# A change to a kernel

A Trainium2 kernel in raw Bass. Each change is traced through the code before it is run; then its result is given, and at the end why.

## The inputs

From the reference program:

~~~python
kernel_name = 'mk_gnn_preln_d2_gnn_r64_05f278'
~~~

The reference program's inputs, by name, type and shape:

~~~text
x: float32 [100000, 64]
src: int32 [50000]
dst: int32 [50000]
edge_type_8: int32 [50000]
L0_gnn_W0: float32 [64, 64]
L0_gnn_b0: float32 [64]
L0_gnn_W1: float32 [64, 64]
L0_gnn_b1: float32 [64]
L0_gnn_W2: float32 [64, 64]
L0_gnn_b2: float32 [64]
L1_gnn_rel_weight: float32 [8, 4, 64, 64]
L1_gnn_attn_vec: float32 [8, 4, 64]
L1_gnn_rel_emb: float32 [8, 64]
~~~

## The kernel

This version passes the check below. Parts that the changes do not touch are left out, as marked.

~~~python
from contextlib import ExitStack
import numpy as np
import concourse.bass as bass
from concourse import mybir
F32 = mybir.dt.float32
BF16 = mybir.dt.bfloat16
I32 = mybir.dt.int32
ALU = mybir.AluOpType
ACT = mybir.ActivationFunctionType
AX = mybir.AxisListType
P = 128
N, E, D, R, H = 100000, 50000, 64, 8, 4
C = 8
EC = -(-E // P)
SC = -(-(EC + 1) // C) * C
assert SC == EC + 1
NCH = SC // C
SLOTS = P * SC
ROWS = SLOTS + N
XW = D + 4
# ... lines 21 to 24 left out
assert 4 * LOOPS + 2 == ND and LASTP * C == N - (ND - 1) * NB
OUTSIDE = float(1 << 23)
MW = H * D + 2 * H
# ... lines 28 to 34 stand in the diff
            return ctx.enter_context(nc.sbuf_tensor(name, shape, dt))
        def psum(name, shape, dt=F32):
            return ctx.enter_context(nc.psum_tensor(name, shape, dt))
        def sem(name):
            return ctx.enter_context(nc.semaphore(name))
# ... lines 40 to 44 left out
        x1slot = dram("x1slot", (SLOTS, D))
        hsrc = dram("hsrc", (SLOTS, D))
        ident = sb("ident", [P, P])
        identb = sb("identb", [P, P], BF16)
# ... lines 49 to 51 left out
        carrym = sb("carrym", [P, P])
# ... lines 53 to 69 left out
        cont = sb("cont", [P, SC])
        ends = sb("ends", [P, SC])
        head = sb("head", [P, SC])
        headend = sb("headend", [P, SC])
# ... lines 74 to 84 left out
        headsum = sb("headsum", [P, MW])
        hpart = sb("hpart", [P, MW])
        idxr = sb("idxr", [P, 2, C], I32)
        datar = sb("datar", [P, 2, C, 4])
        rows = sb("rows", [P, 2, C, XW])
        rows64 = rows[:].rearrange("p v c f -> p (v c f)")[:, 0:2 * C * D].rearrange("p (v c f) -> p v c f", v=2, f=D)
        xd = sb("xd", [P, 4, C, XW])
        lns = sb("lns", [P, 2, 2 * C, 1])
        lnc = sb("lnc", [P, 2, 2 * C, D])
        lnq = sb("lnq", [P, 2, 2 * C, D])
# ... lines 95 to 100 left out
        o1, o2, ox, o3 = (outs[:, n, :, :, :] for n in range(4))
        selfr = sb("selfr", [P, 2, C, XW])
        agg = sb("agg", [P, C, D])
        last = sb("last", [P, D])
        prod = sb("prod", [P, C, MW])
        dsrc = sb("dsrc", [P, C])
        small = sb("small", [P, 12, SC])
# ... lines 108 to 111 left out
        score = sb("score", [P, SC, H])
        dots = sb("dots", [P, 2, SC, H])
        smax = sb("smax", [P, SC, H])
        ex4 = sb("ex4", [P, SC, H])
        edge = sb("edge", [P, H])
        masks = sb("masks", [P, 4, C * P], BF16)
        pairsel = sb("pairsel", [R, 4, P], BF16)
        xm = sb("xm", [P, C, 4 * P])
        twice = dots[:].rearrange("p a c h -> p (a c h)")[:, 0:4 * C * D].rearrange("p (v c f) -> p v c f", v=2, f=2 * D)
        ohT = smax[0:R, :, :].rearrange("p c h -> p (c h)")[:, 0:C * P // 2].bitcast(BF16)
# ... lines 122 to 131 stand in the diff
        s_pad = sem("pads_set")
        s_padv = sem("attention_pad_set")
        s_nodes = sem("nodes_copied")
        s_prep = sem("prep_step")
        s_prepdiag = sem("prep_operand_ready")
        s_prepact = sem("prep_sqrt")
        s_preppe = sem("prep_product")
        s_idx = sem("index_arrays_ready")
        s_turn, s_turn_sp, s_turn_dve = sem("pool_turn"), sem("sp_turn"), sem("dve_turn")
        s_idxr = sem("indices_staged")
        s_rows = [sem(f"rows_gathered{s}") for s in range(2)]
        s_xst = [sem(f"xslot_stored{s}") for s in range(2)]
        s_map = [sem(f"map_scattered{s}") for s in range(2)]
        sems_dense = {}
        for name in ("xc1", "sq1", "var1", "std1", "h0", "h0t_ps", "h0t", "z1", "h1t", "z2", "h2t", "z3",
                     "h3t", "b1", "b2", "b3", "o1", "o2", "x1", "xc2", "sq2", "var2", "std2", "o3", "step"):
            sems_dense[name] = sem("dense_" + name)
        s_xd = [sem(f"dense_x_loaded{u}") for u in range(4)]
        s_dst = [sem(f"dense_stored{v}") for v in range(2)]
        sems_layer = {}
        for name in ("xc1", "sq1", "var1", "std1", "used", "z", "t_ps", "t", "mm", "relu", "back", "u", "xc2", "sq2",
                     "var2", "std2", "o3", "step", "chain_end", "carry"):
            sems_layer[name] = sem("layer_" + name)
        s_self = [sem(f"self_rows_loaded{s}") for s in range(2)]
        s_ust = [sem(f"slots_stored{s}") for s in range(2)]
        s_map_used = sem("row_numbers_made")
        s_loc = [sem(f"attention_rows_loaded{s}") for s in range(2)]
        s_hst = [sem(f"hsrc_stored{s}") for s in range(2)]
        s_out = [sem(f"out_scattered{s}") for s in range(2)]
        sa = {}
# ... lines 162 to 170 stand in the diff
            return v if width is None else v[:, :, 0:width]
        def dense_view(t, first):
            return t[first:first + (ND - 1) * NB, :].rearrange("(k p r) f -> k p r f", p=P, r=C)
        def dense_last(t, first):
            return t[first + (ND - 1) * NB:first + N, :].rearrange("(p r) f -> p r f", r=C)
        def dense_at(t, first, k):
# ... lines 177 to 182 stand in the diff
            def __call__(self, ins):
                self.n += 1
                ins.then_inc(self.semaphore, 1)
                self.eng.wait_ge(self.semaphore, self.base + self.n)
            def restart(self, base):
                self.base, self.n = base, 0
        def bc(ap, shape):
            return ap.broadcast_to(shape)
# ... lines 191 to 244 left out
        def attention_sp(sp):
# ... lines 246 to 252 left out
            def store(i, s):
                t = (NCH - 1) - (2 * i + s)
                sp.wait_ge(s_rows[s], (used(4, i, s) + 1) * (16 * C))
                sp.sem_inc(s_turn_sp, 1)
                sp.dma_start(slots_view(hsrc)[:, bass.ds(t * C, C), :], rows64[:, s, :, :]).then_inc(s_hst[s], 16)
# ... lines 258 to 265 left out
            load(i + 1, 0)
            store(i, 1)
            store(i + 1, 0)
# ... lines 269 to 290 stand in the diff
            def free(i, s):
                if isinstance(i, int) and i == 0:
                    return [(sems_layer["used"], 3 * NCH)]
                return [(sa["used"], 2 * i + s - 1), (s_hst[s], 16 * i)]
# ... lines 295 to 300 stand in the diff
                    pool.wait_ge(s_out[s], i * (16 * C))
                stage(idx_out, k, s)
                pool.wait_ge(sm["o"], k + 1)
                pool.wait_ge(s_idxr, 7 * NCH + k + 1)
                pool.sem_inc(s_turn, 1)
                for c in range(C):
                    pool.indirect_dma_start(out=out[:, :],
# ... lines 308 to 318 stand in the diff
        def score_dve(dve):
            link = Steps(dve, sa["step"])
            PER = C + 5
            def turn(i, s, k):
                t = (NCH - 1) - k
                cols = bass.ds(t * C, C)
                first = isinstance(k, int) and k == 0
                g = rows64[:, s, :, :]
                own = selfr[:, s, :, 0:D]
                dve.wait_ge(s_loc[s], 16 * (i + 1))
                dve.sem_inc(s_turn_dve, 1)
# ... lines 330 to 462 left out
            def turn(i, s, k):
                act.wait_ge(s_rows[s], (used(4, i, s) + 1) * (16 * C))
                nc.scalar.activation(lnq[:, 0, 0:C, :], rows64[:, s, :, :], ACT.Square)
                act.wait_ge(sa["chain"], k + 1)
                nc.scalar.activation(lnq[:, 0, C:2 * C, :], hdb[:], ACT.Square).then_inc(sa["sq"], 1)
                act.wait_ge(sa["ps_t"], k + 1)
                nc.scalar.copy(hT[:, 0, :], bank[0][:])
                nc.scalar.copy(hT[:, 1, :], bank[1][:]).then_inc(sa["t"], 1)
# ... lines 471 to 490 left out
        def score_pe(pe):
            def turn(i, s, k):
# ... lines 493 to 498 left out
                for q in range(4):
                    ins = nc.tensor.transpose(bank[1][:, q * P:(q + 1) * P],
# ... lines 501 to 505 left out
                for a in range(2):
                    for q in range(4):
                        ins = nc.tensor.matmul(bank[2][:, 256 * a + 64 * q:256 * a + 64 * q + 64],
                                               hT[:, a, q * P:(q + 1) * P], avblk[:], start=True, stop=True)
                ins.then_inc(sa["dots"], 1)
            pe.wait_ge(sa["seed"], 1)
            nc.tensor.matmul(bank[5][:, 0:D], carryt[:], last[:], start=True, stop=True).then_inc(sa["seed_ps"], 1)
            turn(0, 0, 0)
            turn(0, 1, 1)
            with pe.Fori(1, NCH // 2) as i:
                turn(i, 0, 2 * i)
                turn(i, 1, 2 * i + 1)
            turn(NCH // 2, 0, NCH - 1)
# ... lines 519 to 552 stand in the diff
                        pe.wait_ge(sm["rawsb"], (t - 1) * 4 + c // 2 + 1)
                    for q in range(4):
                        ins = nc.tensor.matmul(bank[4 + c // 2][:, 256 * (c % 2):256 * (c % 2) + 256],
# ... lines 556 to 755 stand in the diff
                .then_inc(s_nodes, 16)
            sp.wait_ge(s_pad, 5)
# ... lines 758 to 877 left out
        def layer_dve(dve, L):
            sl = sems_layer
            link = Steps(dve, sl["step"])
            LX = (C + 1 + 4 if L > 0 else C + 1 + 4 + 2 + 6)
            LY = (0, 0, 2)[L]
# ... lines 883 to 929 left out
                    nc.vector.tensor_copy(last[:], agg[:, C - 2, :]).then_inc(sl["chain_end"], 1)
# ... lines 931 to 971 left out
            def step(i, s, last_chunk=False):
                t = 2 * i + s
                link.restart(base + first + t * per)
                if s == 0:
                    x_part(i, 1, last_chunk=last_chunk)
                else:
                    x_part(i + 1, 0, last_chunk=last_chunk)
                assert link.n == (lastn if last_chunk else xs), (L, link.n, xs, lastn)
                y_part(i, s)
# ... lines 981 to 1065 left out
            link = Steps(dve, sems_dense["step"])
# ... lines 1067 to 1072 left out
                nc.vector.tensor_copy(o1[:, v, :, :], bank[2][:].rearrange("p (c f) -> p c f", f=D)).then_inc(sd["o1"], 1)
# ... lines 1074 to 1163 left out
            def step(i, u):
                k = 4 * i + u
                not_last = not (isinstance(k, int) and k == ND - 1)
                if not_last:
                    acts_a(k + 1)
                acts_c(k, u, i)
                if not_last:
                    acts_b(k + 1)
                store(k, u)
                if not (isinstance(k, int) and k + 4 >= ND):
                    load(i + 1, u)
# ... lines 1175 to 1301 left out
~~~

## The check

Each version is built for the chip and then run in the instruction-level simulator with its race detector on. The run must end, and the outputs must be finite and agree with the reference within bounds. A version can fail by a data race, a semaphore race, a deadlock, NaN or inf, wrong values, a read of memory that it has not written, or a refusal by the build. The simulator fills memory that was never written with NaN and refuses most reads of bytes that still belong to an earlier tile.

## Change 1, to the kernel above

~~~diff
--- before.py
+++ after.py
@@ -28,7 +28,7 @@
 CURV, MIN_NORM, EPS = 0.01, 1e-10, 1e-6
 MAXNORM = (1.0 - 1e-5) / 0.1
 SQ_FLOOR = 1e-19
-CHAIN = 1
+HEADSTEPS = 8
 def build(nc, x, src, dst, etype, w, b, rel_weight, attn_vec, out):
     with ExitStack() as ctx:
         def sb(name, shape, dt=F32):
@@ -122,10 +122,21 @@
         ohc = smax[:, :, :].rearrange("p c h -> p (c h)")[:, C * P // 2:C * P // 2 + C * R // 2].bitcast(BF16)
         rawsb = hT[:].rearrange("p a b -> p (a b)").rearrange("p (c f) -> p c f", f=H * D)
         sqb = outs[:, 2:4, :, :, :].rearrange("p n v c f -> p (n v c f)").rearrange("p (c f) -> p c f", f=H * D)
-        aggm = xd[:].rearrange("p v c f -> p (v c f)")[:, 0:C * MW].rearrange("p (c f) -> p c f", f=MW)
-        lastm = lnq[:, 1, :, :].rearrange("p c f -> p (c f)")[:, 0:MW]
-        k4 = lnc[:, 1, :, :].rearrange("p c f -> p (c f)")[:, 0:12 * C * H].rearrange("p (n c h) -> p n c h", c=C, h=H)
-        k1 = sb("k1", [P, 6, C])
+        sqa = lnq[:].rearrange("p v c f -> p (v c f)").rearrange("p (c f) -> p c f", f=H * D)
+        aggs = [xd[:].rearrange("p v c f -> p (v c f)")[:, 0:C * MW].rearrange("p (c f) -> p c f", f=MW),
+                small[:].rearrange("p n c -> p (n c)")[:, 4 * SC:4 * SC + C * MW].rearrange("p (c f) -> p c f", f=MW)]
+        headpart = rows[:].rearrange("p v c f -> p (v c f)")[:, 0:C // 2 * MW].rearrange("p (c f) -> p c f", f=MW)
+        upd, updsq = lnc[:, 0, 0:C, :], lnc[:, 1, 0:C, :]
+        scratch = score[:].rearrange("p c h -> p (c h)")
+        CH = C * H
+        def part(first, n):
+            return scratch[:, first:first + n]
+        squares, norms = part(0, 2 * CH + C), part(2 * CH + C, 2 * CH + C)
+        tanh_in, tanh_out = part(4 * CH + 2 * C, CH + C), part(5 * CH + 3 * C, CH + C)
+        logs = part(6 * CH + 4 * C, 3 * CH)
+        ka = [part((9 + n) * CH + 4 * C, CH) for n in range(6)]
+        kb = [part((15 + n) * CH + 4 * C, CH) for n in range(8)]
+        kc = [part((23 + n) * CH + 4 * C, C) for n in range(4)]
         bank = [psum(f"bank{i}", [P, 512]) for i in range(8)]
         s_const = sem("constants_made")
         s_in = sem("inputs_loaded")
@@ -162,9 +173,12 @@
         for name in ("step", "bulk", "chain", "hd", "sq", "ps_t", "t", "dots", "used", "seed", "seed_ps", "bulk_pe",
                      "bulk_op", "bulk_act", "bulk_ln"):
             sa[name] = sem("score_" + name)
+        s_src = [sem(f"message_sources_loaded{s}") for s in range(2)]
+        s_x1 = [sem(f"message_x1_loaded{s}") for s in range(2)]
         sm = {}
-        for name in ("step", "ohc", "oh_ps", "oh", "mask_ps", "mask", "hst", "xm", "raw", "rawsb", "n2", "norm", "tanh", "agg", "aggsq", "N2",
-                     "Nn", "lnt", "n2sum", "N2sum", "tanh_in", "ln", "upd", "updsq", "u2", "un", "ut", "uth", "o", "chain_end", "carry"):
+        for name in ("step", "ohc", "oh_ps", "oh", "mask_ps", "mask", "sources", "xm", "raw", "rawsb", "squares", "log",
+                     "norms", "tanh_in", "tanh", "ln", "scaled", "agg", "aggsq", "upd", "updsq", "head", "headstep",
+                     "o", "chain_end", "carry"):
             sm[name] = sem("msg_" + name)
         def slots_view(t, width=None):
             v = t[0:SLOTS, :].rearrange("(p j) f -> p j f", j=SC)
@@ -177,6 +191,17 @@
             if isinstance(k, int) and k == ND - 1:
                 return dense_last(t, first)
             return dense_view(t, first)[bass.ds(k, 1)].rearrange("k p r f -> (k p) r f")
+        class Marks:
+            def __init__(self, eng, semaphore):
+                self.eng, self.semaphore, self.base, self.n = eng, semaphore, 0, 0
+            def __call__(self, ins):
+                self.n += 1
+                ins.then_inc(self.semaphore, 1)
+                return self.n
+            def wait(self, mark):
+                self.eng.wait_ge(self.semaphore, self.base + mark)
+            def restart(self, base):
+                self.base, self.n = base, 0
         class Steps:
             def __init__(self, eng, semaphore):
                 self.eng, self.semaphore, self.base, self.n = eng, semaphore, 0, 0
@@ -269,22 +294,34 @@
             for s in range(2):
                 sp.wait_ge(s_hst[s], 16 * (NCH // 2 + 1 - s))
             sp.wait_ge(sa["bulk_act"], 5)
-            def load_message(i, s):
+            def load_sources(i, s):
+                t = 2 * i + s
+                if not (isinstance(t, int) and t < 2):
+                    sp.wait_ge(sm["sources"], 2 * t - 2)
+                    sp.sem_inc(s_turn_sp, 1)
+                for half in range(2):
+                    sp.dma_start(twice[:, s, :, D * half:D * half + D], slots_view(hsrc)[:, bass.ds(t * C, C), :]) \
+                        .then_inc(s_src[s], 16)
+            def load_x1(i, s):
                 t = 2 * i + s
                 if not (isinstance(t, int) and t < 2):
                     sp.wait_ge(sm["o"], t - 1)
-                for half in range(2):
-                    sp.dma_start(twice[:, s, :, D * half:D * half + D], slots_view(hsrc)[:, bass.ds(t * C, C), :]) \
-                        .then_inc(s_loc[s], 16)
-                sp.dma_start(selfr[:, s, :, 0:D], slots_view(x1slot)[:, bass.ds(t * C, C), :]).then_inc(s_loc[s], 16)
-            load_message(0, 0)
-            load_message(0, 1)
-            with sp.Fori(1, NCH // 2) as i:
-                load_message(i, 0)
-                load_message(i, 1)
-            load_message(NCH // 2, 0)
-        def rows_loaded(i, s):
-            return 16 * (NCH // 2 + 1 - s) + 48 * (i + 1)
+                    sp.sem_inc(s_turn_sp, 1)
+                sp.dma_start(selfr[:, s, :, 0:D], slots_view(x1slot)[:, bass.ds(t * C, C), :]).then_inc(s_x1[s], 16)
+            load_sources(0, 0)
+            load_sources(0, 1)
+            load_x1(0, 0)
+            load_x1(0, 1)
+            load_sources(1, 0)
+            load_sources(1, 1)
+            with sp.Fori(1, NCH // 2 - 1) as i:
+                for s in range(2):
+                    load_x1(i, s)
+                    load_sources(i + 1, s)
+            load_x1(NCH // 2 - 1, 0)
+            load_sources(NCH // 2, 0)
+            load_x1(NCH // 2 - 1, 1)
+            load_x1(NCH // 2, 0)
         def attention_pool(pool, gather_pass, stage):
             for s in range(2):
                 pool.wait_ge(s_ust[s], dmas(2, NCH // 2 + 1 - s, s))
@@ -295,6 +332,28 @@
             gather_pass(4, row_of_src, table[3], D, ROWS - 1, free, reverse=True, ring=rows64)
             for s in range(2):
                 pool.wait_ge(s_rows[s], used(5, 0, s) * (16 * C))
+            def head_parts(t, s, m=C):
+                if m == C:
+                    pool.wait_ge(sm["agg"], t + 1)
+                else:
+                    pool.wait_ge(sm["chain_end"], 1)
+                pool.sem_inc(s_turn, 1)
+                for half in range(2):
+                    n = min(C // 2, m - half * C // 2)
+                    count = HEADSTEPS * t + half * HEADSTEPS // 2
+                    def then(ins, k):
+                        ins.then_inc(sm["headstep"], 1)
+                        pool.wait_ge(sm["headstep"], count + k)
+                        pool.sem_inc(s_turn, 1)
+                    hb = headend[:, bass.ds(t * C + half * (C // 2), n)].rearrange("p (c k) -> p c k", k=1)
+                    then(nc.gpsimd.tensor_tensor(headpart[:, 0:n, :], aggs[s][:, half * (C // 2):half * (C // 2) + n, :],
+                                                 hb.broadcast_to([P, n, MW]), ALU.mult), 1)
+                    then(nc.gpsimd.tensor_tensor(headpart[:, 0:n - 2, :], headpart[:, 0:n - 2, :], headpart[:, 2:n, :],
+                                                 ALU.add), 2)
+                    then(nc.gpsimd.tensor_tensor(headpart[:, 0, :], headpart[:, 0, :], headpart[:, 1, :], ALU.add), 3)
+                    ins = nc.gpsimd.tensor_tensor(headsum[:], headsum[:], headpart[:, 0, :], ALU.add)
+                    then(ins, 4)
+                nc.gpsimd.sem_inc(sm["head"], 1)
             def scatter(i, s):
                 k = 2 * i + s
                 if not (isinstance(i, int) and i == 0):
@@ -308,11 +367,19 @@
                                             out_offset=bass.IndirectOffsetOnAxis(ap=idxr[:, s, c:c + 1], axis=0),
                                             in_=o1[:, s, c, :], in_offset=None, bounds_check=N - 1,
                                             oob_is_err=False).then_inc(s_out[s], 16)
+            head_parts(0, 0)
+            head_parts(1, 1)
+            head_parts(2, 0)
             scatter(0, 0)
+            head_parts(3, 1)
             scatter(0, 1)
-            with pool.Fori(1, NCH // 2) as i:
-                scatter(i, 0)
-                scatter(i, 1)
+            with pool.Fori(2, NCH // 2) as i:
+                for s in range(2):
+                    head_parts(2 * i + s, s)
+                    scatter(i - 1, s)
+            head_parts(NCH - 1, 0, m=C - 1)
+            scatter(NCH // 2 - 1, 0)
+            scatter(NCH // 2 - 1, 1)
             scatter(NCH // 2, 0)
             for s in range(2):
                 pool.wait_ge(s_out[s], (NCH // 2 + 1 - s) * 16 * C)
@@ -519,34 +586,35 @@
             for n in range(2 * H):
                 pe.wait_ge(sa["bulk_op"], 4 + n + 1)
                 nc.tensor.matmul(bank[5][:, 0:P], ones[:], diag[:], start=True, stop=True).then_inc(sa["bulk_pe"], 1)
+        MASKS = 8
         def message_pe(pe):
-            def mask(t):
-                first = isinstance(t, int) and t == 0
-                if not first:
-                    pe.wait_ge(sm["mask"], 8 * t)
+            def one_hots(t):
+                if not (isinstance(t, int) and t == 0):
+                    pe.wait_ge(sm["mask"], MASKS * t)
                 pe.wait_ge(sm["ohc"], t + 1)
                 bk = bank[2][:].bitcast(BF16)
                 for c in range(C):
-                    ins = nc.tensor.transpose(bk[0:R, c * P:(c + 1) * P],
-                                              ohc[:, c * R:(c + 1) * R], identb[:])
+                    ins = nc.tensor.transpose(bk[0:R, c * P:(c + 1) * P], ohc[:, c * R:(c + 1) * R], identb[:])
                 ins.then_inc(sm["oh_ps"], 1)
-                pe.wait_ge(sm["oh"], t + 1)
-                for n in range(8):
-                    q, half = n // 2, n % 2
-                    if n >= 2:
-                        pe.wait_ge(sm["mask"], 8 * t + n - 1)
-                    nc.tensor.matmul(bank[2 + half][:], pairsel[:, q, :], ohT[:, 512 * half:512 * half + 512],
-                                     start=True, stop=True).then_inc(sm["mask_ps"], 1)
+            def mask(t, n):
+                half, q = n // 4, n % 4
+                if n == 0:
+                    pe.wait_ge(sm["oh"], t + 1)
+                if n >= 2:
+                    pe.wait_ge(sm["mask"], MASKS * t + n - 1)
+                nc.tensor.matmul(bank[2 + n % 2][:], pairsel[:, q, :], ohT[:, 512 * half:512 * half + 512],
+                                 start=True, stop=True).then_inc(sm["mask_ps"], 1)
             def sources(i, s):
                 t = 2 * i + s
-                pe.wait_ge(s_loc[s], rows_loaded(i, s))
+                pe.wait_ge(s_src[s], 32 * (i + 1))
+                if not (isinstance(t, int) and t == 0):
+                    pe.wait_ge(sm["xm"], t * C)
                 for c in range(C):
-                    n = t * C + c
-                    if not (isinstance(n, int) and n < 2):
-                        pe.wait_ge(sm["xm"], n - 1)
-                    two = twice[:, s, c, :]
-                    nc.tensor.transpose(bank[c % 2][:, 0:P], two, ident[:]).then_inc(sm["hst"], 1)
-            def products(t):
+                    ins = nc.tensor.transpose(bank[c // 4][:, c % 4 * P:(c % 4 + 1) * P], twice[:, s, c, :], ident[:])
+                    if c % 4 == 3:
+                        ins.then_inc(sm["sources"], 1)
+            def chunk(i, s, last_mask=False, last_chunk=False):
+                t = 2 * i + s
                 for c in range(C):
                     pe.wait_ge(sm["xm"], t * C + c + 1)
                     if c % 2 == 0 and not (isinstance(t, int) and t == 0):
@@ -556,200 +624,308 @@
                                                xm[:, c, q * P:(q + 1) * P], relw[:, q, :], start=(q == 0), stop=(q == 3))
                     if c % 2 == 1:
                         ins.then_inc(sm["raw"], 1)
+                    if last_chunk:
+                        continue
+                    if c == 1:
+                        one_hots(t + 1)
+                    if c == 6:
+                        sources(i + s, 1 - s)
+                    for n in {2: (0, 1), 4: (2, 3), 5: (4, 5), 6: (6,), 7: (7,)}.get(c, ()):
+                        mask(t + 1, n)
             pe.wait_ge(sa["bulk_act"], 5)
             pe.wait_ge(sa["used"], NCH)
-            mask(0)
+            one_hots(0)
+            for n in range(MASKS):
+                mask(0, n)
             sources(0, 0)
-            mask(1)
-            products(0)
-            def step(i, s):
-                t = 2 * i + s
-                sources(i + s, 1 - s)
-                products(t + 1)
-                if not (isinstance(t, int) and t + 2 >= NCH):
-                    mask(t + 2)
-            step(0, 0)
-            step(0, 1)
-            with pe.Fori(1, NCH // 2 - 1) as i:
-                step(i, 0)
-                step(i, 1)
-            step(NCH // 2 - 1, 0)
-            step(NCH // 2 - 1, 1)
+            chunk(0, 0)
+            chunk(0, 1)
+            with pe.Fori(1, NCH // 2) as i:
+                chunk(i, 0)
+                chunk(i, 1)
+            chunk(NCH // 2, 0, last_chunk=True)
             pe.wait_ge(sm["chain_end"], 1)
-            nc.tensor.matmul(bank[0][:, 0:MW], carrym[:], lastm[:], start=True, stop=True).then_inc(sm["carry"], 1)
+            nc.tensor.matmul(bank[0][:, 0:MW], carrym[:], aggs[0][:, C - 2, :], start=True, stop=True) \
+                .then_inc(sm["carry"], 1)
         def message_act(act):
-            def masks_out(t):
+            def one_hots_in(t):
                 nc.scalar.copy(ohc.rearrange("p (c r) -> p c r", r=R), onehot[:, bass.ds(t * C, C), :]).then_inc(sm["ohc"], 1)
+            def one_hots_out(t):
                 act.wait_ge(sm["oh_ps"], t + 1)
                 nc.scalar.copy(ohT, bank[2][:].bitcast(BF16)[0:R, :]).then_inc(sm["oh"], 1)
-                if not (isinstance(t, int) and t == 0):
+            def mask_out(t, n):
+                half, q = n // 4, n % 4
+                if n == 0 and not (isinstance(t, int) and t == 0):
                     act.wait_ge(sm["xm"], t * C)
-                for n in range(8):
-                    q, half = n // 2, n % 2
-                    act.wait_ge(sm["mask_ps"], 8 * t + n + 1)
-                    nc.scalar.copy(masks[:, q, 512 * half:512 * half + 512], bank[2 + half][:]).then_inc(sm["mask"], 1)
-            def raw_out(t):
-                for m in range(4):
-                    act.wait_ge(sm["raw"], t * 4 + m + 1)
-                    if m == 0 and not (isinstance(t, int) and t == 0):
-                        act.wait_ge(sm["agg"], t)
-                        act.wait_ge(sm["N2"], t)
-                    bk = bank[4 + m][:].rearrange("p (c f) -> p c f", f=H * D)
-                    nc.scalar.activation(sqb[:, 2 * m:2 * m + 2, :], bk, ACT.Square)
-                    nc.scalar.copy(rawsb[:, 2 * m:2 * m + 2, :], bk).then_inc(sm["rawsb"], 1)
-            def root(wait, done, src_, dst_, t):
-                act.wait_ge(sm[wait], t + 1)
-                nc.scalar.activation(dst_, src_, ACT.Ln).then_inc(sm[done], 1)
-                act.wait_ge(sm[done], 2 * t + 1)
-                nc.scalar.activation(dst_, dst_, ACT.Exp, scale=0.5).then_inc(sm[done], 1)
-            def post(t):
-                root("n2", "norm", k4[:, 0, :, :], k4[:, 1, :, :], t)
+                act.wait_ge(sm["mask_ps"], MASKS * t + n + 1)
+                nc.scalar.copy(masks[:, q, 512 * half:512 * half + 512], bank[2 + n % 2][:]).then_inc(sm["mask"], 1)
+            def raw_out(t, m):
+                act.wait_ge(sm["raw"], t * 4 + m + 1)
+                if m == 0 and not (isinstance(t, int) and t == 0):
+                    act.wait_ge(sm["scaled"], t)
+                bk = bank[4 + m][:].rearrange("p (c f) -> p c f", f=H * D)
+                nc.scalar.activation(sqb[:, 2 * m:2 * m + 2, :], bk, ACT.Square)
+                nc.scalar.copy(rawsb[:, 2 * m:2 * m + 2, :], bk).then_inc(sm["rawsb"], 1)
+            def turn(t, stages="AB", ahead=2):
+                if ahead == 2:
+                    one_hots_in(t + 2)
+                act.wait_ge(sm["squares"], t + 1)
+                nc.scalar.activation(squares, squares, ACT.Ln).then_inc(sm["log"], 1)
+                act.wait_ge(sm["log"], t + 1)
+                nc.scalar.activation(norms, squares, ACT.Exp, scale=0.5).then_inc(sm["norms"], 1)
+                if ahead == 2:
+                    one_hots_out(t + 2)
                 act.wait_ge(sm["tanh_in"], t + 1)
-                nc.scalar.activation(k4[:, 2, :, :], k4[:, 3, :, :], ACT.Tanh).then_inc(sm["tanh"], 1)
-                act.wait_ge(sm["agg"], t + 1)
-                nc.scalar.activation(sqb[:], aggm[:, :, 0:H * D], ACT.Square).then_inc(sm["aggsq"], 1)
-                root("N2", "Nn", k4[:, 0, :, :], k4[:, 1, :, :], t)
-                act.wait_ge(sm["lnt"], t + 1)
-                nc.scalar.activation(k4[:, 4, :, :], k4[:, 3, :, :], ACT.Ln, bias=1.0, scale=1.0)
-                nc.scalar.activation(k4[:, 5, :, :], k4[:, 3, :, :], ACT.Ln, bias=1.0, scale=-1.0).then_inc(sm["ln"], 1)
-                act.wait_ge(sm["upd"], t + 1)
-                nc.scalar.activation(lnq[:, 0, 0:C, :], lnc[:, 0, 0:C, :], ACT.Square).then_inc(sm["updsq"], 1)
-                root("u2", "un", k1[:, 0, :], k1[:, 1, :], t)
-                act.wait_ge(sm["ut"], t + 1)
-                nc.scalar.activation(k1[:, 3, :], k1[:, 2, :], ACT.Tanh).then_inc(sm["uth"], 1)
-            masks_out(0)
-            masks_out(1)
-            raw_out(0)
-            def step(t):
-                post(t)
-                if not (isinstance(t, int) and t + 2 >= NCH):
-                    masks_out(t + 2)
-                if not (isinstance(t, int) and t + 1 >= NCH):
-                    raw_out(t + 1)
-            with act.Fori(0, NCH - 2) as t:
-                step(t)
-            step(NCH - 2)
-            step(NCH - 1)
+                nc.scalar.activation(tanh_out, tanh_in, ACT.Tanh).then_inc(sm["tanh"], 1)
+                nc.scalar.activation(logs[:, CH:2 * CH], logs[:, 0:CH], ACT.Ln, bias=1.0, scale=1.0)
+                nc.scalar.activation(logs[:, 2 * CH:3 * CH], logs[:, 0:CH], ACT.Ln, bias=1.0, scale=-1.0) \
+                    .then_inc(sm["ln"], 1)
+                if ahead == 2:
+                    for n in range(4):
+                        mask_out(t + 2, n)
+                if ahead >= 1:
+                    raw_out(t + 1, 0)
+                    raw_out(t + 1, 1)
+                if ahead == 2:
+                    mask_out(t + 2, 4)
+                    mask_out(t + 2, 5)
+                if "A" in stages:
+                    act.wait_ge(sm["agg"], t + 1)
+                    nc.scalar.activation(sqa, aggs_now(t)[:, :, 0:H * D], ACT.Square).then_inc(sm["aggsq"], 1)
+                if ahead >= 1:
+                    raw_out(t + 1, 2)
+                if ahead == 2:
+                    mask_out(t + 2, 6)
+                if ahead >= 1:
+                    raw_out(t + 1, 3)
+                if ahead == 2:
+                    mask_out(t + 2, 7)
+                if "B" in stages:
+                    act.wait_ge(sm["upd"], t)
+                    nc.scalar.activation(updsq, upd, ACT.Square).then_inc(sm["updsq"], 1)
+            slot = [0]
+            def aggs_now(t):
+                return aggs[slot[0]]
+            def turn_in(s, t, **how):
+                slot[0] = s
+                turn(t, **how)
+            for t in range(2):
+                one_hots_in(t)
+                one_hots_out(t)
+                for n in range(6):
+                    mask_out(t, n)
+                    if t == 1 and n == 3:
+                        raw_out(0, 0)
+                        raw_out(0, 1)
+                if t == 1:
+                    raw_out(0, 2)
+                mask_out(t, 6)
+                if t == 1:
+                    raw_out(0, 3)
+                mask_out(t, 7)
+            turn_in(0, 0, stages="A")
+            turn_in(1, 1)
+            with act.Fori(1, NCH // 2 - 1) as i:
+                turn_in(0, 2 * i)
+                turn_in(1, 2 * i + 1)
+            turn_in(0, NCH - 3)
+            turn_in(1, NCH - 2, ahead=1)
+            turn_in(0, NCH - 1, ahead=0)
+            turn_in(1, NCH, stages="B", ahead=0)
+            turn_in(0, NCH + 1, stages="", ahead=0)
         def message_dve(dve):
-            link = Steps(dve, sm["step"])
-            def masked(t):
-                for c in range(C):
-                    n = t * C + c
-                    dve.wait_ge(sm["hst"], n + 1)
-                    dve.wait_ge(sm["mask"], 8 * t + 8)
-                    if c == 0 and not (isinstance(t, int) and t == 0):
-                        dve.wait_ge(sm["raw"], t * 4)
-                    nc.vector.tensor_tensor(xm[:, c, :].rearrange("p (q e) -> p q e", q=4),
-                                            bc(bank[c % 2][:, 0:P].rearrange("p (k e) -> p k e", k=1), [P, 4, P]),
-                                            masks[:, :, c * P:(c + 1) * P], ALU.mult).then_inc(sm["xm"], 1)
-            def q4(n):
-                return k4[:, n, :, :]
+            done = Marks(dve, sm["step"])
+            def masked(t, c):
+                if c % 4 == 0:
+                    dve.wait_ge(sm["sources"], 2 * t + c // 4 + 1)
+                    dve.wait_ge(sm["mask"], MASKS * t + c + 4)
+                if c % 2 == 0 and not (isinstance(t, int) and t == 0):
+                    dve.wait_ge(sm["raw"], (t - 1) * 4 + c // 2 + 1)
+                nc.vector.tensor_tensor(xm[:, c, :].rearrange("p (q e) -> p q e", q=4),
+                                        bc(bank[c // 4][:, c % 4 * P:(c % 4 + 1) * P].rearrange("p (k e) -> p k e", k=1), [P, 4, P]),
+                                        masks[:, :, c * P:(c + 1) * P], ALU.mult).then_inc(sm["xm"], 1)
+            def heads(v):
+                return v.rearrange("p (c h) -> p c h", h=H)
+            def over_features(v):
+                return bc(v.rearrange("p (c h k) -> p c h k", h=H, k=1), [P, C, H, D])
+            def by_head(buf):
+                return buf[:, :, 0:H * D].rearrange("p c (h o) -> p c h o", o=D)
             def factor(t):
                 return bc(small[:, 3, bass.ds(t * C, C)].rearrange("p (c k) -> p c k", k=1), [P, C, H])
-            def post(i, s, t, first=False, last_chunk=False):
-                ext = ex4[:, bass.ds(t * C, C), :]
-                dve.wait_ge(sm["rawsb"], t * 4 + 4)
-                nc.vector.tensor_reduce(q4(6).rearrange("p c h -> p (c h)"), sqb[:].rearrange("p c (h o) -> p (c h) o", o=D),
-                                        AX.X, ALU.add).then_inc(sm["n2sum"], 1)
-                dve.wait_ge(sm["n2sum"], t + 1)
-                nc.vector.tensor_scalar(q4(0), q4(6), SQ_FLOOR, None, ALU.max).then_inc(sm["n2"], 1)
-                dve.wait_ge(sm["norm"], 2 * t + 2)
-                link(nc.vector.tensor_tensor(q4(3), q4(1), factor(t), ALU.mult))
-                nc.vector.tensor_scalar(q4(3), q4(3), MIN_NORM, CURV ** 0.5, ALU.max, ALU.mult).then_inc(sm["tanh_in"], 1)
+            V = nc.vector
+            sqA, sqC, sqB = squares[:, 0:CH], squares[:, CH:CH + C], squares[:, CH + C:]
+            nA, nC, nB = norms[:, 0:CH], norms[:, CH:CH + C], norms[:, CH + C:]
+            tA, tC = tanh_in[:, 0:CH], tanh_in[:, CH:CH + C]
+            thA, thC = tanh_out[:, 0:CH], tanh_out[:, CH:CH + C]
+            def turn(i, s, t, stages="ABC", ahead=True, first=False, last_chunk=False):
+                A, B, Cc = ("A" in stages), ("B" in stages), ("C" in stages)
+                mine, other = aggs[s], aggs[1 - s]
+                if ahead:
+                    for c in range(3):
+                        masked(t + 1, c)
+                if A:
+                    dve.wait_ge(sm["rawsb"], t * 4 + 4)
+                    m = done(V.tensor_reduce(ka[0], sqb.rearrange("p c (h o) -> p (c h) o", o=D), AX.X, ALU.add))
+                    done.wait(m)
+                    V.tensor_scalar(sqA, ka[0], SQ_FLOOR, None, ALU.max).then_inc(sm["squares"], 1)
+                else:
+                    dve.sem_inc(sm["squares"], 1)
+                if B:
+                    wsum, esum = other[:, :, H * D:H * D + H], other[:, :, H * D + H:MW]
+                    b1 = done(V.scalar_tensor_tensor(heads(kb[0]), esum, EPS, wsum, ALU.mult, ALU.add))
+                if ahead:
+                    masked(t + 1, 3)
+                if B:
+                    done.wait(b1)
+                    b1 = done(V.tensor_scalar(kb[0], kb[0], 1e-30, None, ALU.max))
+                if ahead:
+                    masked(t + 1, 4)
+                if B:
+                    done.wait(b1)
+                    b1 = done(V.reciprocal(kb[1], kb[0]))
+                if ahead:
+                    masked(t + 1, 5)
+                dve.wait_ge(sm["norms"], t + 1)
+                if A:
+                    a1 = done(V.tensor_tensor(heads(ka[0]), heads(nA), factor(t), ALU.mult))
+                if B:
+                    done.wait(b1)
+                    b1 = done(V.tensor_tensor(kb[2], nB, kb[1], ALU.mult))
+                if Cc:
+                    ins = V.tensor_scalar(tC, nC, MIN_NORM, CURV ** 0.5, ALU.max, ALU.mult)
+                if A:
+                    done.wait(a1)
+                    ins = V.tensor_scalar(tA, ka[0], MIN_NORM, CURV ** 0.5, ALU.max, ALU.mult)
+                if B:
+                    done.wait(b1)
+                    b1 = done(V.tensor_scalar(kb[2], kb[2], MIN_NORM, None, ALU.max))
+                    done.wait(b1)
+                    b1 = done(V.reciprocal(kb[3], kb[2]))
+                    done.wait(b1)
+                    b1 = done(V.tensor_scalar(kb[3], kb[3], MAXNORM, 1.0, ALU.mult, ALU.min))
+                    done.wait(b1)
+                    b1 = done(V.tensor_tensor(kb[2], kb[2], kb[3], ALU.mult))
+                    done.wait(b1)
+                    b1 = done(V.tensor_scalar(kb[2], kb[2], CURV ** 0.5, MIN_NORM, ALU.mult, ALU.max))
+                    done.wait(b1)
+                    ins = V.tensor_scalar(logs[:, 0:CH], kb[2], 1.0 - 1e-5, None, ALU.min)
+                ins.then_inc(sm["tanh_in"], 1)
+                if ahead:
+                    masked(t + 1, 6)
+                dve.wait_ge(sm["tanh_in"], t + 1)
+                if Cc:
+                    c1 = done(V.reciprocal(kc[0], tC))
+                if B:
+                    b1 = done(V.reciprocal(kb[4], logs[:, 0:CH]))
+                    b2 = done(V.tensor_tensor(kb[5], kb[1], kb[3], ALU.mult))
+                if ahead:
+                    masked(t + 1, 7)
                 dve.wait_ge(sm["tanh"], t + 1)
-                link(nc.vector.tensor_tensor(q4(4), q4(2), q4(2), ALU.mult))
-                link(nc.vector.tensor_scalar(q4(4), q4(4), -1.0, 1.0, ALU.mult, ALU.add))
-                link(nc.vector.tensor_scalar(q4(4), q4(4), EPS, None, ALU.add))
-                link(nc.vector.tensor_tensor(q4(4), q4(4), q4(3), ALU.mult))
-                link(nc.vector.reciprocal(q4(5), q4(4)))
-                link(nc.vector.scalar_tensor_tensor(q4(5), q4(5), 2.0, ext, ALU.mult, ALU.mult))
-                nc.vector.tensor_tensor(prod[:, :, H * D:H * D + H], q4(5), q4(3), ALU.mult)
-                nc.vector.tensor_copy(prod[:, :, H * D + H:MW], ext)
-                link(nc.vector.tensor_tensor(q4(6), q4(5), q4(2), ALU.mult))
-                link(nc.vector.tensor_tensor(q4(6), q4(6), factor(t), ALU.mult))
-                link(nc.vector.tensor_tensor(prod[:, :, 0:H * D].rearrange("p c (h o) -> p c h o", o=D),
-                                             rawsb[:].rearrange("p c (h o) -> p c h o", o=D),
-                                             bc(q4(6).rearrange("p c (h k) -> p c h k", k=1), [P, C, H, D]), ALU.mult))
-                m = C - 1 if last_chunk else C
-                for c in range(m):
-                    if c == 0 and first:
-                        link(nc.vector.tensor_copy(aggm[:, 0, :], prod[:, 0, :]))
-                        continue
-                    before = lastm[:] if c == 0 else aggm[:, c - 1, :]
-                    link(nc.vector.scalar_tensor_tensor(aggm[:, c, :], before, cont[:, bass.ds(t * C + c, 1)], prod[:, c, :],
-                                                        ALU.mult, ALU.add))
-                hb = headend[:, bass.ds(t * C, m)].rearrange("p (c k) -> p c k", k=1)
-                link(nc.vector.tensor_tensor(prod[:, 0:m, :], aggm[:, 0:m, :], bc(hb, [P, m, MW]), ALU.mult))
-                target = headsum if first else hpart
-                link(nc.vector.tensor_reduce(target[:], prod[:, 0:m, :].rearrange("p c f -> p f c"), AX.X, ALU.add))
-                if not first:
-                    link(nc.vector.tensor_tensor(headsum[:], headsum[:], hpart[:], ALU.add))
-                if last_chunk:
-                    nc.vector.tensor_copy(lastm[:], aggm[:, C - 2, :]).then_inc(sm["chain_end"], 1)
-                    dve.wait_ge(sm["carry"], 1)
-                    nc.vector.tensor_tensor(aggm[:, C - 1, :], headsum[:], bank[0][:, 0:MW], ALU.add).then_inc(sm["agg"], 1)
-                else:
-                    nc.vector.tensor_copy(lastm[:], aggm[:, C - 1, :]).then_inc(sm["agg"], 1)
-                dve.wait_ge(sm["aggsq"], t + 1)
-                nc.vector.tensor_reduce(q4(6).rearrange("p c h -> p (c h)"), sqb[:].rearrange("p c (h o) -> p (c h) o", o=D),
-                                        AX.X, ALU.add).then_inc(sm["N2sum"], 1)
-                dve.wait_ge(sm["N2sum"], t + 1)
-                nc.vector.tensor_scalar(q4(0), q4(6), SQ_FLOOR, None, ALU.max).then_inc(sm["N2"], 1)
-                wsum, esum = aggm[:, :, H * D:H * D + H], aggm[:, :, H * D + H:MW]
-                link(nc.vector.scalar_tensor_tensor(q4(7), esum, EPS, wsum, ALU.mult, ALU.add))
-                link(nc.vector.tensor_scalar(q4(7), q4(7), 1e-30, None, ALU.max))
-                link(nc.vector.reciprocal(q4(8), q4(7)))
-                dve.wait_ge(sm["Nn"], 2 * t + 2)
-                link(nc.vector.tensor_tensor(q4(9), q4(1), q4(8), ALU.mult))
-                link(nc.vector.tensor_scalar(q4(9), q4(9), MIN_NORM, None, ALU.max))
-                link(nc.vector.reciprocal(q4(10), q4(9)))
-                link(nc.vector.tensor_scalar(q4(10), q4(10), MAXNORM, 1.0, ALU.mult, ALU.min))
-                link(nc.vector.tensor_tensor(q4(9), q4(9), q4(10), ALU.mult))
-                link(nc.vector.tensor_scalar(q4(9), q4(9), CURV ** 0.5, MIN_NORM, ALU.mult, ALU.max))
-                nc.vector.tensor_scalar(q4(3), q4(9), 1.0 - 1e-5, None, ALU.min).then_inc(sm["lnt"], 1)
-                dve.wait_ge(sm["ln"], t + 1)
-                link(nc.vector.tensor_tensor(q4(4), q4(4), q4(5), ALU.subtract))
-                link(nc.vector.reciprocal(q4(5), q4(3)))
-                link(nc.vector.scalar_tensor_tensor(q4(4), q4(4), 0.5 / H, q4(5), ALU.mult, ALU.mult))
-                link(nc.vector.tensor_tensor(q4(4), q4(4), q4(8), ALU.mult))
-                link(nc.vector.tensor_tensor(q4(4), q4(4), q4(10), ALU.mult))
-                link(nc.vector.tensor_tensor(prod[:, :, 0:H * D].rearrange("p c (h o) -> p c h o", o=D),
-                                             aggm[:, :, 0:H * D].rearrange("p c (h o) -> p c h o", o=D),
-                                             bc(q4(4).rearrange("p c (h k) -> p c h k", k=1), [P, C, H, D]), ALU.mult))
-                nc.vector.tensor_reduce(lnc[:, 0, 0:C, :], prod[:, :, 0:H * D].rearrange("p c (h o) -> p c o h", o=D), AX.X,
-                                        ALU.add).then_inc(sm["upd"], 1)
-                dve.wait_ge(sm["updsq"], t + 1)
-                link(nc.vector.tensor_reduce(k1[:, 4, :], lnq[:, 0, 0:C, :], AX.X, ALU.add))
-                nc.vector.tensor_scalar(k1[:, 0, :], k1[:, 4, :], SQ_FLOOR, None, ALU.max).then_inc(sm["u2"], 1)
-                dve.wait_ge(sm["un"], 2 * t + 2)
-                nc.vector.tensor_scalar(k1[:, 2, :], k1[:, 1, :], MIN_NORM, CURV ** 0.5, ALU.max, ALU.mult).then_inc(sm["ut"], 1)
-                dve.wait_ge(sm["uth"], t + 1)
-                link(nc.vector.reciprocal(k1[:, 4, :], k1[:, 2, :]))
-                link(nc.vector.tensor_tensor(k1[:, 5, :], k1[:, 4, :], k1[:, 3, :], ALU.mult))
-                fb = bc(k1[:, 5, :].rearrange("p (c k) -> p c k", k=1), [P, C, D])
-                link(nc.vector.tensor_tensor(lnc[:, 0, 0:C, :], lnc[:, 0, 0:C, :], fb, ALU.mult))
-                dve.wait_ge(s_loc[s], rows_loaded(i, s))
-                if not (isinstance(i, int) and i == 0):
-                    dve.wait_ge(s_out[s], i * (16 * C))
-                nc.vector.tensor_tensor(o1[:, s, :, :], lnc[:, 0, 0:C, :], selfr[:, s, :, 0:D], ALU.add).then_inc(sm["o"], 1)
-            masked(0)
-            masked(1)
-            link.restart(0)
-            post(0, 0, 0, first=True)
-            start = link.n
-            link.restart(start)
-            masked(2)
-            post(0, 1, 1)
-            per = link.n
-            with dve.Fori(1, NCH // 2) as i:
+                if A:
+                    ext = ex4[:, bass.ds(t * C, C), :]
+                    a1 = done(V.tensor_tensor(ka[0], thA, thA, ALU.mult))
+                    a2 = done(V.tensor_tensor(heads(ka[3]), heads(thA), factor(t), ALU.mult))
+                if Cc:
+                    done.wait(c1)
+                    c1 = done(V.tensor_tensor(kc[1], kc[0], thC, ALU.mult))
+                if A:
+                    done.wait(a1)
+                    a1 = done(V.tensor_scalar(ka[0], ka[0], -1.0, 1.0, ALU.mult, ALU.add))
+                    V.tensor_copy(prod[:, :, H * D + H:MW], ext)
+                    done.wait(a1)
+                    a1 = done(V.tensor_scalar(ka[0], ka[0], EPS, None, ALU.add))
+                if B:
+                    done.wait(b2)
+                    b2 = done(V.tensor_tensor(kb[4], kb[4], kb[5], ALU.mult))
+                if A:
+                    done.wait(a1)
+                    a1 = done(V.tensor_tensor(ka[0], ka[0], tA, ALU.mult))
+                    done.wait(a1)
+                    a1 = done(V.reciprocal(ka[1], ka[0]))
+                if Cc:
+                    done.wait(c1)
+                    c1 = done(V.tensor_tensor(upd, upd, bc(kc[1].rearrange("p (c k) -> p c k", k=1), [P, C, D]), ALU.mult))
+                if A:
+                    done.wait(a1)
+                    a1 = done(V.scalar_tensor_tensor(heads(ka[1]), heads(ka[1]), 2.0, ext, ALU.mult, ALU.mult))
+                if Cc:
+                    dve.wait_ge(s_x1[s], 16 * i)
+                    if not (isinstance(i, int) and i <= 1):
+                        dve.wait_ge(s_out[s], (i - 1) * (16 * C))
+                    done.wait(c1)
+                    V.tensor_tensor(o1[:, s, :, :], upd, selfr[:, s, :, 0:D], ALU.add).then_inc(sm["o"], 1)
+                if A:
+                    done.wait(a1)
+                    a1 = done(V.tensor_tensor(ka[2], ka[1], ka[3], ALU.mult))
+                    V.tensor_tensor(prod[:, :, H * D:H * D + H], heads(ka[1]), heads(tA), ALU.mult)
+                    done.wait(a1)
+                    V.tensor_tensor(by_head(prod), by_head(rawsb), over_features(ka[2]), ALU.mult).then_inc(sm["scaled"], 1)
+                if B:
+                    dve.wait_ge(sm["ln"], t + 1)
+                    b1 = done(V.tensor_tensor(kb[6], logs[:, CH:2 * CH], logs[:, 2 * CH:3 * CH], ALU.subtract))
+                    done.wait(b1)
+                    b1 = done(V.scalar_tensor_tensor(kb[6], kb[6], 0.5 / H, kb[4], ALU.mult, ALU.mult))
+                if A:
+                    dve.wait_ge(sm["scaled"], t + 1)
+                    n = C - 1 if last_chunk else C
+                    for c in range(n):
+                        if c == 0 and first:
+                            ins = V.tensor_copy(mine[:, 0, :], prod[:, 0, :])
+                        else:
+                            before = other[:, C - 1, :] if c == 0 else mine[:, c - 1, :]
+                            ins = V.scalar_tensor_tensor(mine[:, c, :], before, cont[:, bass.ds(t * C + c, 1)], prod[:, c, :],
+                                                         ALU.mult, ALU.add)
+                        if c < n - 1:
+                            done.wait(done(ins))
+                    if last_chunk:
+                        ins.then_inc(sm["chain_end"], 1)
+                        dve.wait_ge(sm["carry"], 1)
+                        dve.wait_ge(sm["head"], NCH)
+                        V.tensor_tensor(mine[:, C - 1, :], headsum[:], bank[0][:, 0:MW], ALU.add).then_inc(sm["agg"], 1)
+                    else:
+                        ins.then_inc(sm["agg"], 1)
+                if B:
+                    done.wait(b1)
+                    dve.wait_ge(sm["head"], t)
+                    b1 = done(V.tensor_tensor(by_head(other), by_head(other), over_features(kb[6]), ALU.mult))
+                    done.wait(b1)
+                    V.tensor_reduce(upd, other[:, :, 0:H * D].rearrange("p c (h o) -> p c o h", o=D), AX.X, ALU.add) \
+                        .then_inc(sm["upd"], 1)
+                if A:
+                    dve.wait_ge(sm["aggsq"], t + 1)
+                    a1 = done(V.tensor_reduce(ka[4], sqa.rearrange("p c (h o) -> p (c h) o", o=D), AX.X, ALU.add))
+                if B:
+                    dve.wait_ge(sm["updsq"], t)
+                    b1 = done(V.tensor_reduce(kc[2], updsq, AX.X, ALU.add))
+                if A:
+                    done.wait(a1)
+                    a1 = done(V.tensor_scalar(sqB, ka[4], SQ_FLOOR, None, ALU.max))
+                if B:
+                    done.wait(b1)
+                    b1 = done(V.tensor_scalar(sqC, kc[2], SQ_FLOOR, None, ALU.max))
+                if A or B:
+                    done.wait(b1 if B else a1)
+            V.memset(squares, 1.0)
+            V.memset(tanh_in, 1.0)
+            V.memset(logs, 0.5)
+            done.wait(done(V.memset(headsum[:], 0.0)))
+            for c in range(C):
+                masked(0, c)
+            turn(0, 0, 0, stages="A", first=True)
+            turn(0, 1, 1, stages="AB")
+            start = done.n
+            turn(1, 0, 2)
+            per = done.n - start
+            turn(1, 1, 3)
+            with dve.Fori(2, NCH // 2) as i:
                 for s in range(2):
-                    t = 2 * i + s
-                    link.restart(start + (t - 1) * per)
-                    masked(t + 1)
-                    post(i, s, t)
-                    assert link.n == per
-            link.restart(start + (NCH - 2) * per)
-            post(NCH // 2, 0, NCH - 1, last_chunk=True)
+                    done.restart(start + (2 * i + s - 2) * per)
+                    turn(i, s, 2 * i + s)
+                    assert done.n == per
+            done.restart(start + (NCH - 3) * per)
+            turn(NCH // 2, 0, NCH - 1, ahead=False, last_chunk=True)
+            turn(NCH // 2, 1, NCH, stages="BC", ahead=False)
+            turn(NCH // 2 + 1, 0, NCH + 1, stages="C", ahead=False)
         @block.sync
         def _(sp):
             sp.dma_start(nodes.rearrange("(a n) f -> a (n f)", a=16), x.rearrange("(a n) f -> a (n f)", a=16)) \
~~~

### Trace

1. Inventory, in diff order.
- Constants: `CHAIN` goes, `HEADSTEPS = 8` comes.
- Views: `sqa` on `lnq`; `aggs` on `xd` and `small`; `headpart` on `rows`; `upd`/`updsq` on `lnc`; `squares`, `norms`, `logs`, `ka`, `kb`, `kc` on `score`. `k1` goes.
- Semaphores: `s_src`, `s_x1`, a new `sm` list, class `Marks`.
- SP: `load_sources` and `load_x1` replace `load_message`.
- Pool: `head_parts` accumulates `headsum`; scatters lag it.
- PE: four source transposes per bank in banks 0-1, masks in banks 2-3, raw in banks 4-7, interleaved.
- ACT: one `Ln`/`Exp` over all of `squares`, for three chunks in flight.
- DVE: `turn` with stages A, B, C for chunks t, t-1, t-2.

2. View sizes. SC=392, NCH=49, MW=264, CH=32. `aggs[0]` needs 2112 of 2176 floats. `aggs[1]` runs from 1568 to 3680 of 4704, above row 3 that `factor` reads. `headpart` is 1056 of 1088 and `sqa` is 2048 of 2048. The last `kc` ends at 26*32+32+8+8 = 880 of 1568. All fit. `sm` shrinks from 31 names to 26 and four new semaphores are added, so the semaphore total does not grow.

3. SP. Does a load overwrite sources still being transposed? For t=2, `wait_ge(sm["sources"], 2)` means both transpose groups of chunk 0 are complete. `s_src` grows by 32 per load pair, and PE waits for `32 * (i + 1)`. For x1, t=2 waits `o` >= 1, which is chunk 0's read. DVE stage C at t=2, i=1 waits `s_x1[0]` >= 16; at t=49, i=24 it waits `s_x1[1]` >= 384, and the odd slot gets 24 loads. These counts agree.

4. Pool. `head_parts(0,0)` waits `agg` 1, after the DVE waited for the `headsum` memset. Each half makes four increments with a full wait after each, so dependent Pool instructions are separated. Operands are SBUF only. With m=7 the second half has n=3: element 0 gains element 2, then element 1. Does DVE overwrite an aggregate still being read? Turn t writes `aggs[s]`, last used by chunk t-2; turn t-1 stage B waited `head` >= t-1. That line closes the reuse against Pool's reads.

5. PE and ACT ordering. For chunk t+1, `one_hots` waits `mask` >= 8(t+1), so bank 2's readers of the previous masks are done. Masks alternate banks 2 and 3, each waiting for the evacuation two earlier. In ACT turn 0, masks 0-3 of chunk 2 precede `raw_out(1, 0)`. PE issues those masks after c=2 and c=4 of chunk 1, needing xm entries from DVE turn 0. Masks 4-5 follow c=5, mask 6 follows c=6, mask 7 follows c=7. ACT takes raw 0-1, masks 4-5, raw 2, mask 6, raw 3, mask 7, compatible with PE's order. No cycle appears. `sources` waits for all eight xm reads before rewriting banks 0-1.

6. DVE counters. After turn 1 `start = done.n`; turn 2 gives `per`; turn 4 restarts at start+2*per and turn 48 at start+46*per. Those match. Is `ka[3]` waited for? `a2` precedes later `a1` marks on the same counter, so waiting for those covers it. WAR on `upd` against ACT's `Square` closes with the `updsq` wait of the previous turn.

7. Stage skew on the shared `squares` tile. Columns are sqA 0-31, sqC 32-39, sqB 40-71. DVE starts with `V.memset(squares, 1.0)`. ACT executes `nc.scalar.activation(squares, squares, ACT.Ln)`: input and output are the same tile, all 72 columns. What remains in a part that no stage refreshes?

8. Turn 0, stages="A". sqA is written, sqC and sqB are 1.0. `Ln` leaves sqC = ln(1) = 0 and sqB = 0. At the end of turn 0, A writes `sqB` from `ka[4]`. `sqC` is written only under `if B:`, which is false.

9. Turn 1, stages="AB". A rewrites sqA and increments `squares` to 2. sqC still holds 0. ACT then runs `Ln` over all 72 columns, computing ln(0) = -inf in columns 32-39. The `Exp` gives 0 there. Stage C is absent, so `nC` is not consumed, and B writes a finite sqC at the end of turn 1. The infinity is nevertheless written on the way, on every schedule. The first memset protects only the first trip because `Ln` works in place.

10. Middle turn, t=20. sqA is refreshed at its start, sqB and sqC at the end of turn 19. Every column is at least SQ_FLOOR, so the logarithm is finite.

11. Tail, t=49, stages="BC". DVE only does `dve.sem_inc(sm["squares"], 1)`. sqA holds turn 48's logarithms. A squared norm below 1 leaves a negative number, whose logarithm is NaN; `Exp` writes NaN into `nA`. At t=50 sqB is stale as well. Stages B and C do not read `nA`, and stage C alone does not read `nB`, so outputs need not be touched.

12. Does the same happen to the other shared tiles? `Tanh` goes from `tanh_in` to `tanh_out`, and the logs go from `logs[:, 0:CH]` to other columns. Their memset values survive, so stale parts stay finite.

13. Weighing. Buffers, waits and bank order hold in the printed lines. The certain event is -inf from ACT's `Ln` in turn 1, with likely NaN in the two tail turns. The check counts non-finite values on the way, so a failure by inf is forecast. The remaining doubt is whether values in unused columns are noticed; if not, the outputs should agree.

Verdict before the run: it produces NaN or inf (chance of passing: 17 in 100).

### Result

The version produced NaN or inf.

~~~text
NonfiniteError: dt.float32@score_set:[[1568, 128], [1, 72]]_acted has 1 nan elements, 0.010850694444444444%
~~~

## Trying a fix

Step 11: `[1, 72]` is `squares` within `score`'s 1568 columns. One NaN in 9216 fits a stale negative logarithm in a tail turn, not step 9's 1024 elements. `Ln` must preserve `squares`; `norms` is already ordered for ACT's writes.

~~~diff
--- before.py
+++ after.py
@@ -671,7 +671,7 @@
                     one_hots_in(t + 2)
                 act.wait_ge(sm["squares"], t + 1)
-                nc.scalar.activation(squares, squares, ACT.Ln).then_inc(sm["log"], 1)
+                nc.scalar.activation(norms, squares, ACT.Ln).then_inc(sm["log"], 1)
                 act.wait_ge(sm["log"], t + 1)
-                nc.scalar.activation(norms, squares, ACT.Exp, scale=0.5).then_inc(sm["norms"], 1)
+                nc.scalar.activation(norms, norms, ACT.Exp, scale=0.5).then_inc(sm["norms"], 1)
                 if ahead == 2:
                     one_hots_out(t + 2)
~~~

Unrefreshed columns of `squares` now keep 1.0 or an older floored sum, so every logarithm is finite. The `log` wait separates `Ln` from the in-place `Exp`. DVE's earlier reads of `norms` end before the `squares` increment that admits `Ln`, and its next reads wait for `Exp`. No count or space total changes. The remaining risk is a race or wrong value that the stop at the NaN hid, perhaps in the final carry or scatters. Chance of passing: 80 in 100.

The patched version passed the check.

The run confirms that keeping `Ln` out of `squares` removes the NaN and that the check finds no second fault behind it; the patched version was not run on a chip. It does not show which turn failed. The patch cures the fault and gives up neither a wait nor an overlap. Another place to mend is an unused part of `score`, whose last `kc` ends at column 872, as the target of `Ln`.

## Why change 1 failed

A stage that is switched off must leave its columns fit for the next pass, so a fused function that overwrites its own input there must leave values that it can take again, or the columns must be refreshed. This is arithmetic on the code, plus the checker's objection to NaN in values that no stage reads.

Before the change, `root` sent `Ln` from `src_` to `dst_` and ran `Exp` in place on `dst_`, and DVE refreshed each source in every chunk.

The operations are elementwise and the active stages read none of the stale columns, so by the printed code a chip's outputs would be unharmed and only the checker objects (not run).

The trace in hindsight. Steps 7 to 11 reach the in-place `Ln` over stages that are switched off; step 11 has the event that best fits the message.

Step 13 is false in its forecast of the kind of value: "so a failure by inf is forecast". The message reports one NaN, while turn 1 would give -inf in all of `sqC`. Whether the checker lets -inf pass, or the simulator's `Ln` of 0 differs, stays open, and the patched version's pass does not settle it.

Step 2 is false in "26*32+32+8+8 = 880". The last `kc` starts at 26*32+32 = 864 and ends at 872, still inside `score`.

The result settles step 13's doubt whether unused columns are noticed: a NaN in them is.

To carry over. When several pipeline stages are fused into one in-place activation, check each column range in every trip where a stage is skipped, as in the first and last trips here: unless something refreshes the range, the function is then applied to its own output, even if nobody reads the result.
